# A change to a kernel

A Trainium2 kernel in raw Bass. Each change is traced through the code before it is run; then its result is given, and at the end why.

## The inputs

From the reference program:

~~~python
kernel_name = 'mk_xattn_ffn_d4_seqx_r8_1cff67'
~~~

The reference program's inputs, by name, type and shape:

~~~text
x: float32 [2, 256, 512]
ctx_4096: float32 [2, 512, 512]
mask_BxSxS2_ff0: float32 [2, 256, 512]
mask_SxS2_bk0: bool [256, 512]
L0_xattn_wq: float32 [512, 4096]
L0_xattn_wk: float32 [512, 1024]
L0_xattn_wv: float32 [512, 1024]
L0_xattn_wo: float32 [4096, 512]
L0_ffn_w12: float32 [1024, 512]
L0_ffn_b12: float32 [1024]
L0_ffn_w3: float32 [512, 512]
L0_ffn_b3: float32 [512]
L1_xattn_Wq: float32 [1536, 512]
L1_xattn_Wk: float32 [384, 512]
L1_xattn_Wv: float32 [384, 512]
L1_xattn_Wo: float32 [512, 1536]
L1_ffn_W_base: float32 [512, 512]
L1_ffn_b_base: float32 [512]
L1_ffn_W_router: float32 [8, 512]
L1_ffn_b_router: float32 [8]
L1_ffn_lora_A: float32 [8, 512, 16]
L1_ffn_lora_B: float32 [8, 16, 512]
L2_xattn_Wq: float32 [512, 4096]
L2_xattn_Wk: float32 [512, 512]
L2_xattn_Wv: float32 [512, 512]
L2_xattn_Wo: float32 [4096, 512]
L2_ffn_A: float32 [64, 16, 512]
L2_ffn_B: float32 [64, 512, 16]
L2_ffn_Wr: float32 [64, 512]
L3_xattn_w_q: float32 [512, 512]
L3_xattn_w_k: float32 [128, 512]
L3_xattn_w_v: float32 [128, 512]
L3_xattn_w_out: float32 [512, 512]
L3_ffn_W1: float32 [2048, 512]
L3_ffn_b1: float32 [2048]
L3_ffn_W2: float32 [512, 2048]
L3_ffn_b2: float32 [512]
~~~

## The kernel

This version passes the check below. Parts that the changes do not touch are left out, as marked.

~~~python
from contextlib import ExitStack
import numpy as np
import concourse.bass as bass
from concourse import mybir
ALU = mybir.AluOpType
ACT = mybir.ActivationFunctionType
AX = mybir.AxisListType
F32 = mybir.dt.float32
F32R = mybir.dt.float32r
BF16 = mybir.dt.bfloat16
F16 = mybir.dt.float16
U8 = mybir.dt.uint8
P = 128
B, SQ, SK, D = 2, 256, 512, 512
T = B * SQ
C = B * SK
DK = D // P
TT = T // P
HG = 4
# ... lines 20 to 22 left out
FFN_H = 2048
# ... lines 24 to 30 left out
        self.scale = float(hd) ** -0.5
        self.packed = hd == 96
        self.ahead = self_keys
        self.qt = 3 if self.packed else HG
# ... lines 35 to 38 left out
TILES = 2 * B * HG
UNITS = B * HG
P_SCALE, V_SCALE = 2.0 ** 15, 2.0 ** 14
V_LEAST = 1e-30
PIPE = TILES + 4
def program(nc, A, out):
    ctx = ExitStack()
    with ctx:
# ... lines 47 to 49 left out
        def at(name, shape, dt, kb):
            return nc.alloc_sbuf_tensor_at(name, shape, dt, offset=base + int(kb * KB))
        def sem(name):
            return ctx.enter_context(nc.semaphore(name))
# ... lines 54 to 57 left out
        W = {"q": [at("wq_hi", [P, 4, 512], F32R, 64), at("wq_lo", [P, 4, 512], F32R, 72)],
# ... lines 59 to 63 left out
        ident = at("ident", [P, P], F32, 116)
# ... lines 65 to 70 left out
        nmax = at("nmax", [P, TILES], F32, 116.8125)
        rsum = at("rsum", [P, TILES], F32, 116.875)
        rinv = at("rinv", [P, TILES], F32, 116.9375)
        R0 = 117.5
# ... lines 75 to 79 left out
        def attention_space(l):
# ... lines 81 to 88 left out
            s.q = [[take(f"q{i}_{n}", [P, HG, T], F32R) for n in ("hi", "lo")] for i in range(2)]
            s.k = [take("k_hi", [P, B, l.keys], F32R), take("k_lo", [P, B, l.keys], F32R)]
            s.v = take("v", [P, B, 2 * l.kt, l.hd], F16)
            s.pt = take("pt", [P, 3, 2, 2 * l.kt, P], F16)
            s.ab = take("ab", [P, 3, 2, l.keys], F16)
            s.vs = take("vs", [P, B, l.keys], F32)
            s.vab = take("vab", [P, B, 2, l.keys], F16)
            if l.rope:
                s.cos, s.sin = take("cos", [P, SK], F32), take("sin", [P, SK], F32)
                s.ra, s.rb = take("ra", [P, 2, 512], F32), take("rb", [P, 2, 512], F32)
                s.mask = take("mask", [P, TT, SK], F32)
# ... lines 100 to 111 stand in the diff
        l3o = at("l3_o", [P, 2, SQ], F32, R0 + 86)
        l3r = at("l3_r", [P, 2, SQ], F32, R0 + 88)
        vmax = at("v_max", [P, B, 2], F32, 117.03125)
        vlim = at("v_limit", [P, B], F32, 117.0625)
        vdiv = at("v_divisor", [P, B], F32, 117.09375)
        vrec = at("v_inverse", [P, 2, B], F32, 117.125)
        vout = at("v_out_scale", [P, 2, B], F32, 117.15625)
# ... lines 119 to 150 left out
        HT = FFN_H // P
        q_w2 = at("q_w2", [P, HT, D], BF16, 32)
        q_w1 = [at(f"q_w1_{i}", [P, 2, FFN_H], BF16, kb) for i, kb in enumerate((48, 96))]
# ... lines 154 to 158 left out
        q_b1 = at("q_b1", [P, HT], F32, 61.25)
# ... lines 160 to 174 left out
        w1_ints = nc.dram_tensor("first_weight_rounded", (P, DK, FFN_H), BF16, kind="Internal").ap()
        w2_ints = nc.dram_tensor("second_weight_rounded", (P, HT, D), BF16, kind="Internal").ap()
# ... lines 177 to 187 left out
        ps_s = ctx.enter_context(nc.psum_tensor("ps_s", [P, 4, 512], F32))
        ps_t = [ctx.enter_context(nc.psum_tensor(f"ps_t{i}", [P, 512], F32)) for i in range(3)]
        ps_o = ctx.enter_context(nc.psum_tensor("ps_o", [P, 512], F32))
        turn_banks = [ps_t[0], ps_t[1], ps_t[2], ps_o]
        ring = [ps_s[:, i, :] for i in range(4)]
# ... lines 193 to 195 left out
        s_lay = sem("layer_consts_in")
# ... lines 197 to 208 left out
        w_in = {r: sem(f"w_{r}_in") for r in ("q", "kv", "o", "f")}
        w_rdy = {r: sem(f"w_{r}_split") for r in ("q", "kv", "o", "f")}
# ... lines 211 to 244 left out
        s_wout = [sem("even_rounded_rows_stored"), sem("odd_rounded_rows_stored")]
        s_wback = [sem("first_weight_rounded_in"), sem("second_weight_rounded_in")]
        s_out = sem("stored")
# ... lines 248 to 252 left out
        START = {}
# ... lines 254 to 286 left out
        def load(sp, role, n, src, before, parts=P, cols=512, tiles=4):
            if before is not None:
                sp.wait_ge(w_rdy[before[0]], before[1] * 8)
            sp.dma_start(RAW[role][0:parts, 0:tiles, 0:cols], src).then_inc(w_in[role], 16)
# ... lines 291 to 301 left out
        def split(pool, role, n, used, piece, parts=P, cols=512, flat=False):
# ... lines 303 to 306 left out
            w, hi, lo = (a[:, :, :].rearrange("p a n -> p (a n)")[:, piece * cols:(piece + 1) * cols] if flat else
# ... lines 308 to 429 left out
        def hi_act(e, dst, src, g, scale=1.0):
            e.wait_ge(g_full, g + 1)
            e.activation(dst, src, ACT.Copy, scale=scale).then_inc(g_hi, 1)
        def lo_dve(e, dst, hi, src, hin, scale=1.0):
# ... lines 434 to 573 left out
        row_maxima, row_rounding = RowMaxima(), RowRounding()
        class Attention:
# ... lines 576 to 592 left out
                def job(name, g, slots):
                    kind, i = name[0].lower(), int(name[1])
                    j = Job(len(self.jobs), kind, g, i, name[0].isupper(), slots[-1])
                    self.jobs.append(j)
                    for part, k in enumerate(slots):
                        self.parts.setdefault(k, []).append((j, part))
                    self.ended.setdefault(j.end, []).append(j)
# ... lines 600 to 852 left out
            def bank(self, j):
                return (ring[3] if self.l.rope else ps_t[0][:, :], ps_t[2][:, :])[j.n % 2]
# ... lines 855 to 993 left out
                def attend(u):
                    b = u // HG % B
                    if u % HG == 0 and u // UNITS % l.kv_every == 0:
                        e.wait_ge(s_vT[b], 16 * (c.sets + u // UNITS // l.kv_every + 1))
                    for t in (2 * u, 2 * u + 1):
                        n = c.tile + t
                        e.wait_ge(s_pT[n % 3], 16 * (n // 3 + 1))
                    if u >= 1:
                        e.wait_ge(s_olo, c.unit + u)
                    o = ps_o[0:hd, 0:SQ].rearrange("p (t q) -> p t q", t=2)
                    for kk in range(l.kt):
                        mm = passes(e, o, [sp.v[:, b, part + kk, :] for part in (0, l.kt)],
                                    [sp.pt[:, u % 3, :, part + kk, :] for part in (0, l.kt)], kk == 0, kk == l.kt - 1)
                    mm.then_inc(s_pv, 1)
# ... lines 1008 to 1018 left out
            def act(self, e):
                l, c, sp = self.l, self.c, self.s
                hd = l.hd
                for k in self.slots:
# ... lines 1023 to 1044 left out
                    for kv, b in self.sets.get(k, ()):
# ... lines 1046 to 1048 left out
                        e.activation(sp.vab[0:hd, b, 0, :], sp.vs[0:hd, b, :], ACT.Copy,
                                     scale=vrec[0:hd, kv % 2, b:b + 1]).then_inc(s_va, 1)
                    if 0 <= k < self.N:
                        i = k % TILES
                        e.wait_ge(s_max, c.tile + k + 1)
                        e.activation(self.scores_out(k), self.scores_out(k), ACT.Exp, bias=nmax[:, i:i + 1],
                                     scale=-1.0 if l.rope else 1.0, accum_out=rsum[:, i:i + 1]).then_inc(s_exp, 1)
                    if self.rounding:
                        self.rounding.act_spread(e, k, self.row_piece_at, self.row_bank)
                    for j in self.ended.get(k - 2, ()):
                        if j.rope is not None:
                            e.wait_ge(s_ra, j.rope + 1)
                            e.activation(self.qk_tile(j, 0), sp.ra[:, j.rope % 2, :], ACT.Copy,
                                         scale=l.scale if j.kind == "q" else 1.0).then_inc(g_hi, 1)
                    u = self.unit_at(k)
                    if u is not None:
                        kv, b = u // UNITS // l.kv_every, u // HG % B
                        e.wait_ge(s_pv, c.unit + u + 1)
                        e.activation(self.o_planes(u, hd)[0], ps_o[0:hd, 0:SQ], ACT.Copy,
                                     scale=vout[0:hd, kv % 2, b:b + 1]).then_inc(s_ohi, 1)
            def dve(self, e, link):
                l, c, sp = self.l, self.c, self.s
                hd = l.hd
                def largest(k):
                    g, i = k // TILES, k % TILES
                    b, qt = i // (2 * HG), i % 2
# ... lines 1075 to 1081 left out
                def values_scale(j):
                    e.wait_ge(s_kept, c.kept + j.kept + 1)
                    e.tensor_reduce(vmax[0:hd, j.i, int(j.own):int(j.own) + 1], self.kept(j), AX.X, ALU.max,
                                    apply_absolute_value=True).then_inc(g_free, 1)
# ... lines 1086 to 1184 left out
        s_f0e, s_f0s, s_f0hi, s_f0lo = (sem(f"f0_{n}") for n in ("exp", "bias_negated", "hi", "lo"))
# ... lines 1186 to 1195 left out
        def f0_pool(e):
            e.wait_ge(w_in["o"], c0.o * 16 + 16)
            e.wait_ge(g_full, c0.g - 4)
            for j in range(4):
                w, hi, lo = (a[:, :, j * P:(j + 1) * P] for a in (raw_big, *W["o"]))
# ... lines 1201 to 1225 left out
        def f0_act(e):
            for j in range(4):
# ... lines 1228 to 1231 left out
                e.activation(f0_e[:, j % 2, :], ring_of(2 * j, c0), ACT.Exp, bias=f0_nb[:, j:j + 1],
                             scale=-1.0).then_inc(s_f0e, 1)
# ... lines 1234 to 1337 left out
        def f2_pe(e):
# ... lines 1339 to 1355 left out
            for half, (role, n) in enumerate((("f", 2), ("o", c2.o + 2))):
                e.wait_ge(w_rdy[role], 8 * n)
# ... lines 1358 to 1367 left out
        def f2_act(e):
            for t in range(TT):
                e.wait_ge(s_f2m, 1)
                e.activation(f2_g[:, t, :], f2_s[:, t, :], ACT.Exp, bias=f2_nm[:, t:t + 1]).then_inc(s_f2e, 1)
            for half in range(2):
                turn_act(e, c2.g + 9 + 4 * half, c2.hi + 4 * half, f2_h[half], banks_at(c2.g + 9 + 4 * half))
        def f2_dve(e, link):
            e.wait_ge(s_f2r, 1)
            e.tensor_copy(f2_tok[0:64, 0, 0, :], ps_t[0][0:64, :]).then_inc(s_f2c, 1)
# ... lines 1377 to 1400 left out
                                    ring_of(n, c2).rearrange("p (k r) -> p k r", r=16),
                                    f2_g[:, t, 32 * half:32 * half + 32].unsqueeze(2).to_broadcast([P, 32, 16]),
                                    ALU.mult).then_inc(g_free, 1)
            for half in range(2):
# ... lines 1405 to 1412 stand in the diff
                self.n, self.kind, self.blk, self.i, self.slots, self.end = n, kind, blk, i, slots, slots[-1]
                self.hi = None
            def bank(self):
                if self.n < 4 or self.n == 5:
                    return ring[self.n % 4 if self.n < 4 else 0]
                return ring[0] if self.n == L3_JOBS - 1 else ps_t[2][:, :]
        def l3_plan():
            jobs = []
# ... lines 1421 to 1427 stand in the diff
                job("q", 0, m, *([m - 7] * 4))
            in_quad("v", 1, 0, 0)
            in_quad("k", 1, 0, 1)
            for m in range(4):
                in_quad("q", 1, m, 3 + m)
            for blk in (2, 3):
                first = 8 * (blk - 1)
                in_quad("k", blk, 0, first)
                in_quad("o", blk - 2, 0, first + 2)
                in_quad("o", blk - 2, 1, first + 3)
                for m in range(4):
# ... lines 1439 to 1475 stand in the diff
            e.dma_start(raw_kv[:, :, 192:256], A["l3_wkv"][1][:, :, 128:192]).then_inc(w_in["kv"], 16)
            load(e, "q", c3.q, A["l3_wq"][0], ("o", c3.o))
            e.wait_ge(g_full, c2.g)
            e.dma_start(l3m8[:, :, :], A["l3_mask"]).then_inc(s_lay, 16)
            e.dma_start(l3sel[:, :], A["l3_sel"]).then_inc(s_lay, 16)
# ... lines 1481 to 1488 stand in the diff
                w = raw_kv[:, piece, 0:cols]
                hi, lo = W["kv"][0][:, piece, 0:cols], W["kv"][1][:, piece, 0:cols]
                e.tensor_tensor(hi, w, one[:, 0:1].to_broadcast([P, cols]), ALU.mult).then_inc(w_rdy["kv"], 1)
                e.wait_ge(w_rdy["kv"], 8 * (c3.kv + which) + 2 * piece + 1)
                e.tensor_tensor(lo, w, hi.bitcast(F32), ALU.subtract).then_inc(w_rdy["kv"], 1)
        def l3_pool_first(e):
            e.wait_ge(g_full, c2.g + 1)
# ... lines 1496 to 1502 stand in the diff
                    split_all(e, "o", c3.o, None)
                if k == 16:
                    e.wait_ge(s3["job_full"], find3["k", 1, 0].n + 1)
                    l3_split_kv(e, 1, 128)
                if k == 33:
                    e.wait_ge(s3["job_full"], find3["q", 1, 3].n + 1)
                if 33 <= k < 37:
                    split(e, "q", c3.q + 1, None, k - 33)
                if k == 82:
                    e.wait_ge(s3["job_full"], find3["o", 1, 1].n + 1)
                if 82 <= k < 86:
                    split(e, "o", c3.o + 1, None, k - 82)
                if k == 96:
                    e.wait_ge(s3["job_full"], find3["q", 3, 3].n + 1)
                if 96 <= k < 100:
                    split(e, "q", c3.q + 2, None, k - 96)
                if k % 8 == 1 and 0 <= k - 9 < N3:
                    u = (k - 9) // 8
# ... lines 1521 to 1535 stand in the diff
                    e.wait_ge(s3["scaled"], u + 1)
                    if blk >= 2:
                        e.wait_ge(s3["job_full"], find3["o", blk - 2, 1].n + 1)
                    e.tensor_tensor(hi, l3o[:, u % 2, :], one[:, 0:1].to_broadcast([P, SQ]), ALU.mult).then_inc(s3["ohi"], 1)
                    e.wait_ge(s3["ohi"], u + 1)
                    e.tensor_tensor(lo, l3o[:, u % 2, :], hi.bitcast(F32), ALU.subtract).then_inc(s3["olo"], 1)
                if k == 118:
                    norms[7].pool_half(e, 0)
# ... lines 1544 to 1549 stand in the diff
                    e.wait_ge(w_rdy["o"], 8 * (c3.o + j.blk // 2 + 1))
                e.wait_ge(s3["olo"], 4 * j.blk + part + 1)
                t = 2 * (j.blk % 2) + j.i
                mm = passes(e, o, planes(l3ot, slice(None), part, slice(t * P, (t + 1) * P)),
                            planes(W["o"], slice(None), part, slice(None)), part == 0, part == 3)
            elif j.kind == "q":
                b = j.blk % 2
                if part == 0:
                    e.wait_ge(w_rdy["q"], 8 * (c3.q + j.blk // 2 + 1))
# ... lines 1559 to 1562 left out
            else:
                b = j.blk % 2
                if part == 0:
                    e.wait_ge(w_rdy["kv"], 8 * (c3.kv + 1 + (j.kind == "k" and j.blk >= 2)))
                c = P if j.kind == "v" else 0
                mm = passes(e, o, planes(W["kv"], slice(None), part, slice(c, c + P)),
                            planes(cT, slice(None), part, slice(b * SK, (b + 1) * SK)), part == 0, part == DK - 1)
            if part == 3:
                mm.then_inc(s3["job_full"], 1)
        def l3_pe_first(e):
            for j in jobs3[0:2]:
                for part in range(4):
                    if part == 0:
                        last = c3.g - 8
# ... lines 1577 to 1612 stand in the diff
                if k % 4 == 0 and 0 <= k < N3:
# ... lines 1614 to 1643 stand in the diff
            def job_out(j):
                e.wait_ge(s3["job_full"], j.n + 1)
                if j.kind == "k":
                    if j.blk >= 2:
                        e.wait_ge(s3["S"], 32 * (j.blk - 1))
                    e.activation(l3y[j.blk % 2][0][:, :], j.bank(), ACT.Copy).then_inc(s3["job_hi"], 1)
                elif j.kind == "q":
                    if j.hi >= 2:
# ... lines 1652 to 1683 stand in the diff
                    c = k % TILES
# ... lines 1685 to 1692 stand in the diff
                    e.wait_ge(s3["job_hi"], j.hi + 1)
                    y = l3y[j.blk % 2]
                    e.tensor_tensor(y[1][:, :], j.bank(), y[0][:, :].bitcast(F32), ALU.subtract).then_inc(s3["job_out"], 1)
                elif j.kind == "q":
                    e.wait_ge(s3["job_hi"], j.hi + 1)
                    e.scalar_tensor_tensor(out=l3x[j.blk % 2][:, j.i, :], in0=j.bank()[:, 0:SQ], scalar=l3sel[:, 0:1],
                                           in1=l3t[:, j.hi % 2, :].bitcast(F32), op0=ALU.mult, op1=ALU.add)\
# ... lines 1700 to 1706 stand in the diff
                    if j.blk >= 2:
                        e.wait_ge(s3["job_out"], find3["o", j.blk - 2, j.i].n + 1)
                    e.tensor_tensor(x[:, t, :], j.bank(), x[:, t, :], ALU.add).then_inc(s3["job_out"], 1)
                    if j.blk >= 2 and t < TT - 1:
                        e.wait_ge(s3["job_out"], j.n + 1)
                        e.bn_stats(st[:, t, :], x[:, t, :])
            def largest(i):
# ... lines 1714 to 1722 stand in the diff
            e.tensor_scalar(l3selq[:, 0:1], l3sel[:, 1:2], 0.25, None, ALU.mult).then_inc(s3["sel"], 1)
            link(e.tensor_scalar(l3mask[:, :, :], l3m8[:, :, :], -1.0, -NEG, ALU.add, ALU.mult))
            job_out(jobs3[0])
            for k in slots3:
                if k == 122:
# ... lines 1728 to 1746 stand in the diff
                    e.wait_ge(s3["exp"], 8 * u + 8)
# ... lines 1748 to 1760 stand in the diff
                    e.wait_ge(s3["job_out"], find3["o", 2, 1].n + 1)
                    norms[7].dve_stats(e, link, 0)
            e.wait_ge(s3["job_out"], L3_JOBS)
        cf = START["f3"]
        s4 = {n: sem(f"f3_{n}") for n in ("x_mask", "x_kept",
                                         "out_full", "out_kept", "int_full", "int_out", "row_full", "row_out", "largest", "diag",
                                         "x_int", "summed", "masks", "h_scaled", "h_int", "h_int_dve", "kept_max", "magnitude", "x_magnitude", "hi", "lo", "used", "acc", "finished", "added", "dequantised", "outliers_added",
                                         "x_staged")}
        INT_BEHIND = {7: 0, 9: 1, 11: 2, 12: 3, 13: 4, 14: 5}
        EARLY = len(INT_BEHIND)
        DVE_TILES = (0, 3, 6, 9, 12, 15)
# ... lines 1772 to 1801 stand in the diff
                else:
                    e.wait_ge(s4["finished"], t + 1 - sum(p < t for p in POOL_OUT))
                e.dma_start(out[t // 2, t % 2 * P:(t % 2 + 1) * P, :], x[:, t, :]).then_inc(s_out, 16)
            e.wait_ge(s_out, 16 * TT)
        def f3_split(e, cc, piece):
            role = "qo"[cc % 2]
            n = (cf.q, cf.o)[cc % 2] + cc // 2
            if piece == 0:
                e.wait_ge(w_in[role], 16 * n + 16)
            w = raw_of(cc)[:, piece, :]
            hi, lo = W[role][0][:, piece, :], W[role][1][:, piece, :]
            e.tensor_tensor(hi, w, one[:, 0:1].to_broadcast([P, 512]), ALU.mult).then_inc(w_rdy[role], 1)
            e.wait_ge(w_rdy[role], 8 * n + 2 * piece + 1)
            e.tensor_tensor(lo, w, hi.bitcast(F32), ALU.subtract).then_inc(w_rdy[role], 1)
        def f3_pool(e):
            for cc in range(1, 8):
                if cc == 1:
                    e.wait_ge(s3["job_full"], L3_JOBS)
                elif cc < 6:
                    e.wait_ge(s4["out_full"], 4 * (cc - 1))
                else:
                    e.wait_ge(s4["used"], 4 * (cc - 5))
                for piece in range(4):
                    f3_split(e, cc, piece)
# ... lines 1826 to 1836 stand in the diff
                e.activation(xT[0][:, d, :], xF[:, d, :], ACT.Copy, scale=q_mo[:, d:d + 1]).then_inc(g_hi, 1)
            for d in range(DK):
                e.wait_ge(g_full, cf.g - 4 + d + 1)
                e.activation(xF[:, d, :], last_norm_banks[d], ACT.Copy).then_inc(s4["x_kept"], 1)
# ... lines 1841 to 1843 left out
        def f3_norm_dve(e, link):
            def lo(d):
                e.wait_ge(g_hi, START["ln7"].hi + d + 1)
                e.scalar_tensor_tensor(out=xT[1][:, d, :], in0=xF[:, d, :], scalar=q_mo[:, d:d + 1],
                                       in1=xT[0][:, d, :].bitcast(F32), op0=ALU.mult, op1=ALU.subtract).then_inc(g_free, 1)
# ... lines 1849 to 1856 left out
        def f3_pe(e):
# ... lines 1858 to 1861 left out
            def spread(o, scales):
# ... lines 1863 to 1865 left out
            def out_first(j):
                chunk, role = j // 4, "qo"[(j // 4) % 2]
                if j % 4 == 0:
                    e.wait_ge(w_rdy[role], 8 * ((cf.q, cf.o)[chunk % 2] + chunk // 2 + 1))
                if j >= 2:
                    e.wait_ge(s4["out_kept"], j - 1)
                for d in range(DK):
                    if j == 0:
                        e.wait_ge(g_free, cf.g - 3 + d)
# ... lines 1875 to 1877 left out
            def int_first(j):
                if j == 0:
                    e.wait_ge(s_wback[0], 32)
# ... lines 1881 to 1887 left out
            def out_second(hb):
                cc, role = 4 + hb // 4, "qo"[(hb // 4) % 2]
# ... lines 1890 to 2086 left out
        def _(e):
# ... lines 2088 to 2107 left out
        def _(e):
# ... lines 2109 to 2140 left out
        def _(e):
# ... lines 2142 to 2161 left out
        def _(e):
# ... lines 2163 to 2189 left out
        def _(e):
            links = [0]
            def link(ins):
                links[0] += 1
                ins.then_inc(s_link, 1)
                e.wait_ge(s_link, links[0])
# ... lines 2196 to 2257 left out
    a["l3_wq"] = groups(wq.T, 2)
# ... lines 2259 to 2262 left out
    lo = (np.arange(128) % 32 >= 16).astype(np.float32)
    a["l3_sel"] = np.stack([lo * np.float32(0.25), 1 - 2 * lo], 1).astype(np.float32)
    a["f3_w1"] = groups(i["L3_ffn_W1"].T, 4)
# ... lines 2266 to 2279 left out
    A = {k[3:]: nc.dram_tensor(k, v.shape, _mybir.dt.from_np(v.dtype), kind="ExternalInput").ap() for k, v in arrays.items()}
# ... lines 2281 to 2284 left out
~~~

## The check

Each version is built for the chip and then run in the instruction-level simulator with its race detector on. The run must end, and the outputs must be finite and agree with the reference within bounds. A version can fail by a data race, a semaphore race, a deadlock, NaN or inf, wrong values, a read of memory that it has not written, or a refusal by the build. The simulator fills memory that was never written with NaN and refuses most reads of bytes that still belong to an earlier tile.

## Change 1, to the kernel above

~~~diff
--- before.py
+++ after.py
@@ -100,12 +100,18 @@
             return s
         SP = {l.name: attention_space(l) for l in (L0, L1, L2)}
         l3x = [at(f"l3_x{i}", [P, 4, SQ], F32R, R0 + 4 * i) for i in range(2)]
-        l3pt = [[at(f"l3_pt{i}_{n}", [P, 4, SQ], F32R, R0 + 8 + 8 * i + 4 * j) for j, n in enumerate(("hi", "lo"))]
-                for i in range(2)]
-        l3p = at("l3_p", [P, 6, SK], F32, R0 + 24)
+        l3pt = [at(f"l3_pt{i}", [P, 2, 8, P], F16, R0 + 8 + 4 * i) for i in range(6)]
+        l3ab = [at(f"l3_ab{i}", [P, 2, SK], F16, R0 + kb) for i, kb in enumerate((66, 68, 70, 72, 32, 34))]
+        l3ones = at("l3_ones", [P, P], F32, R0 + 64)
+        l3diag = at("l3_diag", [P, P], F32, R0 + 64.5)
+        l3vmax = at("l3_vmax", [P, B], F32, R0 + 65)
+        l3vlim = at("l3_vlimit", [P, B], F32, R0 + 65.0625)
+        l3vdiv = at("l3_vdivisor", [P, B], F32, R0 + 65.125)
+        l3vrec = at("l3_vinverse", [P, B], F32, R0 + 65.1875)
+        l3vout = at("l3_vout_scale", [P, B], F32, R0 + 65.25)
         l3ot = [at(f"l3_ot_{n}", [P, 4, T], F32R, R0 + 36 + 8 * j) for j, n in enumerate(("hi", "lo"))]
         l3rb = at("l3_rb", [P, 2, 2, P], F32, R0 + 52)
-        l3v = [at(f"l3_v{i}", [P, 4, 640], F32R, R0 + 54 + 10 * i) for i in range(2)]
+        l3v = [at(f"l3_v{i}", [P, 4, 640], F16, R0 + 54 + 5 * i) for i in range(2)]
         l3mask = at("l3_mask", [P, 2, SK], F32, R0 + 74)
         l3y = [[at(f"l3_y{i}_{n}", [P, SK], F32R, R0 + 78 + 4 * i + 2 * j) for j, n in enumerate(("hi", "lo"))]
                for i in range(2)]
@@ -1405,8 +1411,10 @@
                 turn_dve(e, c2.g + 9 + 4 * half, c2.hi + 4 * half, f2_h[half], banks_at(c2.g + 9 + 4 * half))
             add_to_x(e, 17, c2, True)
         c3 = START["l3"]
-        s3 = {n: sem(f"l3_{n}") for n in ("S", "max", "exp", "rec", "T", "thi", "tlo", "pv", "spread", "scaled", "ohi", "olo", "zero", "sel",
+        s3 = {n: sem(f"l3_{n}") for n in ("S", "max", "exp", "first_part", "second_part", "rec", "aside", "aside_free", "vhi",
+                                         "vdiag", "vscale", "pv", "spread", "scaled", "ohi", "olo", "zero", "sel",
                                          "job_full", "job_hi", "job_out")}
+        s3_crossed = [sem(f"l3_probs_crossed_{i}") for i in range(6)]
         N3 = 4 * 32
         class Job3:
             def __init__(self, n, kind, blk, i, slots):
@@ -1421,7 +1429,7 @@
             def job(kind, blk, i, *slots):
                 jobs.append(Job3(len(jobs), kind, blk, i, slots))
             def in_quad(kind, blk, i, quad):
-                job(kind, blk, i, 4 * quad, 4 * quad, 4 * quad + 1, 4 * quad + 1)
+                job(kind, blk, i, 4 * quad + 2, 4 * quad + 2, 4 * quad + 3, 4 * quad + 3)
             job("k", 0, 0, *([-9] * 4))
             job("v", 0, 0, *([-8] * 4))
             for m in range(4):
@@ -1439,37 +1447,35 @@
                     in_quad("q", blk, m, first + 4 + m)
             in_quad("o", 2, 0, 26)
             in_quad("o", 2, 1, 28)
-            job("o", 3, 0, 128, 129, 130, 134)
-            job("o", 3, 1, 131, 132, 133, 134)
+            job("o", 3, 0, 128, 129, 130, 137)
+            job("o", 3, 1, 131, 132, 133, 137)
             for i, j in enumerate(j for j in jobs if j.kind in "kq"):
                 j.hi = i
             return jobs
         jobs3 = l3_plan()
         L3_JOBS = len(jobs3)
         find3 = {(j.kind, j.blk, j.i): j for j in jobs3}
-        slots3 = range(-7, 136)
+        slots3 = range(-7, 139)
         steps3, ended3 = {}, {}
         for j in jobs3:
             for part, k in enumerate(j.slots):
                 steps3.setdefault(k, []).append((j, part))
             ended3.setdefault(j.end, []).append(j)
-        pieces3, piece_at3, lo_count3 = [], {}, []
+        aside3, aside_bank = {}, ps_o[:, SQ:512]
         for k in slots3:
+            for at_k, piece in ((-5, ("max", 0)), (6, ("max", 1))):
+                if k == at_k:
+                    aside3[piece] = len(aside3)
             if k % 32 == 4 and 0 <= k < N3:
-                piece_at3["v", k // 32] = len(pieces3)
-                pieces3.append("v")
+                aside3["v", k // 32] = len(aside3)
             if k % 8 == 2 and 0 <= k - 10 < N3:
-                piece_at3["r", (k - 10) // 8] = len(pieces3)
-                pieces3.append("r")
-            if 0 <= k - 2 < N3:
-                piece_at3["t", k - 2] = len(pieces3)
-                pieces3.append("t")
-        for p in range(len(pieces3)):
-            lo_count3.append(sum(x != "r" for x in pieces3[:p + 1]))
+                aside3["r", (k - 10) // 8] = len(aside3)
         def l3_tile(i):
             return i // 32, i // 8 % 4, i // 4 % 2 * 2 + i % 2, i // 2 % 2
         def l3_unit(i):
             return i // 4 * 2 + i % 2
+        def l3_bank(i):
+            return (ring[0], ring[1], ring[2], ring[3], ps_t[0][:, :], ps_t[1][:, :])[i % 6]
         def l3_sp(e):
             e.wait_ge(w_rdy["kv"], 8 * c3.kv)
             e.dma_start(raw_kv[:, :, 0:192], A["l3_wkv"][0]).then_inc(w_in["kv"], 16)
@@ -1481,8 +1487,20 @@
             e.wait_ge(w_rdy["kv"], 8 * (c3.kv + 1))
             e.dma_start(raw_kv[:, :, 0:128], A["l3_wkv"][1][:, :, 0:128]).then_inc(w_in["kv"], 16)
             load(e, "o", c3.o, A["l3_wo"][0], ("q", c3.q + 1))
-            load(e, "q", c3.q + 1, A["l3_wq"][1], ("o", c3.o + 1))
-            load(e, "o", c3.o + 1, A["l3_wo"][1], ("q", c3.q + 2))
+            for k in range(1, N3 + 1):
+                i = k - 1
+                u = l3_unit(i)
+                e.wait_ge(s3["second_part"], i + 1)
+                if u >= 6:
+                    e.wait_ge(s3["pv"], u - 5)
+                e.dma_start_transpose(l3pt[u % 6][:, l3_tile(i)[3], :, :], l3ab[i % 6][:, :, :].rearrange("p a n -> p (a n)"))\
+                    .then_inc(s3_crossed[i % 6], 16)
+                if k == 10:
+                    load(e, "q", c3.q + 1, A["l3_wq"][1], ("o", c3.o + 1))
+                if k == 40:
+                    load(e, "o", c3.o + 1, A["l3_wo"][1], ("q", c3.q + 2))
+                if k in F3_LOADS_AT:
+                    f3_sp_ahead(e, F3_LOADS_AT.index(k))
         def l3_split_kv(e, which, cols):
             e.wait_ge(w_in["kv"], 16 * c3.kv + (32 if which == 0 else 48))
             for piece in range(4):
@@ -1496,7 +1514,8 @@
             l3_split_kv(e, 0, 256)
             split_all(e, "q", c3.q, c2.g + 5)
             for par in range(2):
-                e.memset(l3v[par][:, :, :].rearrange("p t c -> p (t c)").bitcast(F32), 0.0).then_inc(s3["zero"], 1)
+                e.memset(l3v[par][:, :, :].rearrange("p t c -> p (t c)"), 0.0).then_inc(s3["zero"], 1)
+            e.memset(l3ones[:, :], 1.0).then_inc(s3["zero"], 1)
         def l3_pool(e):
             for k in slots3:
                 if k == 0:
@@ -1521,15 +1540,15 @@
                     c = u % 2 * 8
                     e.wait_ge(s3["rec"], u + 1)
                     if u >= 2:
-                        e.wait_ge(s3["T"], piece_at3["r", u - 2] + 1)
+                        e.wait_ge(s3["aside"], aside3["r", u - 2] + 1)
                     for qt in range(2):
                         last = e.tensor_tensor(l3rb[:, u % 2, qt, :].rearrange("p (a b r) -> p a b r", b=2, r=32),
                                                rinv[:, c:c + 8].rearrange("p (a t b) -> p t a b", t=2, b=2)[:, qt, :, :].unsqueeze(3)
                                                .to_broadcast([P, 2, 2, 32]),
                                                one[:, 0:1].unsqueeze(2).unsqueeze(3).to_broadcast([P, 2, 2, 32]), ALU.mult)
                     last.then_inc(s3["spread"], 1)
-                if k % 8 == 5 and 0 <= k - 13 < N3:
-                    u = (k - 13) // 8
+                if k % 8 == 0 and 0 <= k - 16 < N3:
+                    u = (k - 16) // 8
                     blk, m, _, _ = l3_tile(8 * u)
                     b = blk % 2
                     hi, lo = [a[:, m, b * SQ:(b + 1) * SQ] for a in l3ot]
@@ -1544,6 +1563,8 @@
         def l3_project(e, j, part):
             if part == 0 and j.n >= 4:
                 e.wait_ge(s3["job_out"], {4: 0, 5: 1, L3_JOBS - 1: j.n - 1}.get(j.n, j.n) or 1)
+            if part == 0 and j.n == L3_JOBS - 1:
+                e.wait_ge(s3["second_part"], N3)
             o = j.bank()
             if j.kind == "o":
                 if part == 0:
@@ -1577,36 +1598,36 @@
                         e.wait_ge(g_free, last + (j.n - last) % 4 + 1)
                     l3_project(e, j, part)
         def l3_pe(e):
-            def take_turn_bank(p):
-                if p >= 2:
-                    if pieces3[p - 2] == "r":
-                        e.wait_ge(s3["thi"], p - 1)
-                    else:
-                        e.wait_ge(s3["tlo"], lo_count3[p - 2])
-                return ps_t[p % 2]
+            def take_aside(p):
+                if p:
+                    e.wait_ge(s3["aside_free"], p)
+                return aside_bank
             def scores(quad, qt):
                 blk, m, g0, _ = l3_tile(4 * quad)
                 if qt == 0 and quad % 2 == 0:
                     e.wait_ge(s3["job_out"], max(6, find3["q", blk, m].n + 1))
-                if quad:
-                    e.wait_ge(s3["max"], 4 * quad - 2 + 2 * qt)
+                pair = 2 * quad + qt
+                if pair >= 3:
+                    e.wait_ge(s3["second_part"], 2 * (pair - 3) + 2)
                 for gi in range(2):
                     r = slice(32 * (g0 + gi), 32 * (g0 + gi) + 32)
                     for y in range(2):
-                        mm = e.matmul(ring[2 * qt + gi], l3x[blk % 2][r, m, qt * P:(qt + 1) * P], l3y[blk % 2][y][r, :],
+                        mm = e.matmul(l3_bank(2 * pair + gi), l3x[blk % 2][r, m, qt * P:(qt + 1) * P], l3y[blk % 2][y][r, :],
                                       start=y == 0, stop=y == 1)
                         if y == 1:
                             mm.then_inc(s3["S"], 1)
             def attend(u):
                 blk, m, g, _ = l3_tile(u // 2 * 4 + u % 2)
                 if u % 16 == 0:
-                    e.wait_ge(s3["tlo"], lo_count3[piece_at3["v", blk]])
-                e.wait_ge(s3["tlo"], lo_count3[piece_at3["t", u // 2 * 4 + 2 + u % 2]])
+                    e.wait_ge(s3["aside_free"], aside3["v", blk] + 1)
+                for i in (u // 2 * 4 + u % 2, u // 2 * 4 + u % 2 + 2):
+                    e.wait_ge(s3_crossed[i % 6], 16 * (i // 6 + 1))
                 if g == 0 and u:
                     e.wait_ge(s3["scaled"], u // 4)
                 for k in range(4):
                     for y in range(2):
-                        mm = e.matmul(ps_o[:, 0:SQ], l3v[blk % 2][:, k, g * P:(g + 1) * P], l3pt[u % 2][y][:, k, :],
+                        mm = e.matmul(ps_o[:, 0:SQ].rearrange("p (t q) -> p t q", t=2), l3v[blk % 2][:, k, g * P:(g + 1) * P],
+                                      l3pt[u % 6][:, :, 4 * y + k, :],
                                       start=g == 0 and k == 0 and y == 0, stop=g == 3 and k == 3 and y == 1)
                 mm.then_inc(s3["pv"], 1)
             for k in slots3:
@@ -1614,30 +1635,28 @@
                     scores(k // 4, 1)
                 if k % 32 == 4 and 0 <= k < N3:
                     blk = k // 32
-                    o = take_turn_bank(piece_at3["v", blk])
+                    o = take_aside(aside3["v", blk])
                     r = slice(64 * (blk // 2), 64 * (blk // 2) + 64)
                     e.wait_ge(s3["job_out"], find3["v", blk % 2, 0].n + 1)
                     for t in range(4):
                         mm = e.transpose(o[:, t * 64:(t + 1) * 64], l3vs[r, blk % 2, t * P:(t + 1) * P], ident[r, r])
-                    mm.then_inc(s3["T"], 1)
+                    mm.then_inc(s3["aside"], 1)
+                if k in (-5, 6):
+                    b = int(k == 6)
+                    o = take_aside(aside3["max", b])
+                    e.wait_ge(s3["vdiag"], b + 1)
+                    e.matmul(o[:, 0:P], l3ones[:, :], l3diag[:, :], start=True, stop=True).then_inc(s3["aside"], 1)
                 if k % 8 == 2 and 0 <= k - 10 < N3:
                     u = (k - 10) // 8
-                    o = take_turn_bank(piece_at3["r", u])
+                    o = take_aside(aside3["r", u])
                     e.wait_ge(s3["spread"], u + 1)
                     for qt in range(2):
                         mm = e.transpose(o[:, qt * P:(qt + 1) * P], l3rb[:, u % 2, qt, :], ident[:, :])
-                    mm.then_inc(s3["T"], 1)
-                if k % 4 >= 2 and 0 <= k - 6 < N3:
-                    attend((k - 6) // 4 * 2 + k % 2)
+                    mm.then_inc(s3["aside"], 1)
+                if k % 4 in (1, 2) and 0 <= k - 9 < N3:
+                    attend((k - 9) // 4 * 2 + (k - 1) % 4)
                 for j, part in steps3.get(k, ()):
                     l3_project(e, j, part)
-                if 0 <= k - 2 < N3:
-                    i = k - 2
-                    o = take_turn_bank(piece_at3["t", i])
-                    e.wait_ge(s3["exp"], i + 1)
-                    for kk in range(4):
-                        mm = e.transpose(o[:, kk * P:(kk + 1) * P], l3p[:, i % 6, kk * P:(kk + 1) * P], ident[:, :])
-                    mm.then_inc(s3["T"], 1)
                 if k % 4 == 1 and 0 <= k + 3 < N3:
                     scores((k + 3) // 4, 0)
         def l3_act(e):
@@ -1652,32 +1671,24 @@
                         e.wait_ge(s3["job_out"], jobs3[j.n - 2].n + 1)
                     e.activation(l3t[:, j.hi % 2, :], j.bank()[:, 0:SQ], ACT.Copy, scale=l3selq[:, 0:1]).then_inc(s3["job_hi"], 1)
             e.wait_ge(s3["sel"], 1)
-            e.wait_ge(s3["zero"], 2)
+            e.wait_ge(s3["zero"], 3)
             job_out(jobs3[0])
             for k in slots3:
                 if k % 32 == 5 and 0 <= k < N3:
                     blk = k // 32
-                    p = piece_at3["v", blk]
-                    e.wait_ge(s3["T"], p + 1)
+                    e.wait_ge(s3["aside"], aside3["v", blk] + 1)
+                    e.wait_ge(s3["vscale"], blk % 2 + 1)
                     if blk >= 2:
                         e.wait_ge(s3["pv"], 16 * (blk - 1))
                     e.activation(l3v[blk % 2][:, :, :].rearrange("p t (g c) -> p t g c", c=160)[:, :, :, 0:16],
-                                 ps_t[p % 2][:, 0:256].rearrange("p (t g d) -> p t g d", t=4, d=16), ACT.Copy).then_inc(s3["thi"], 1)
+                                 aside_bank[:, 0:256].rearrange("p (t g d) -> p t g d", t=4, d=16), ACT.Copy,
+                                 scale=l3vrec[:, blk % 2:blk % 2 + 1]).then_inc(s3["vhi"], 1)
                 if k % 8 == 3 and 0 <= k - 11 < N3:
                     u = (k - 11) // 8
-                    p = piece_at3["r", u]
-                    e.wait_ge(s3["T"], p + 1)
+                    e.wait_ge(s3["aside"], aside3["r", u] + 1)
                     if u >= 2:
                         e.wait_ge(s3["scaled"], u - 1)
-                    e.activation(l3r[:, u % 2, :], ps_t[p % 2][:, 0:SQ], ACT.Copy).then_inc(s3["thi"], 1)
-                if 0 <= k - 3 < N3:
-                    i = k - 3
-                    p, u, qt = piece_at3["t", i], l3_unit(i), l3_tile(i)[3]
-                    e.wait_ge(s3["T"], p + 1)
-                    if u >= 2:
-                        e.wait_ge(s3["pv"], u - 1)
-                    e.activation(l3pt[u % 2][0][:, :, qt * P:(qt + 1) * P],
-                                 ps_t[p % 2][:, :].rearrange("p (k q) -> p k q", q=P), ACT.Copy).then_inc(s3["thi"], 1)
+                    e.activation(l3r[:, u % 2, :], aside_bank[:, 0:SQ], ACT.Copy).then_inc(s3["aside_free"], 1)
                 for j in ended3.get(k - 1, ()):
                     job_out(j)
                 if 0 <= k < N3:
@@ -1685,8 +1696,12 @@
                     e.wait_ge(s3["max"], k + 1)
                     if k >= TILES:
                         e.wait_ge(s3["rec"], k // 8 - 1)
-                    e.activation(l3p[:, k % 6, :], l3p[:, k % 6, :], ACT.Exp, bias=nmax[:, c:c + 1], scale=-1.0,
-                                 accum_out=rsum[:, c:c + 1]).then_inc(s3["exp"], 1)
+                    o = l3_bank(k)
+                    e.activation(o, o, ACT.Exp, bias=nmax[:, c:c + 1], scale=-1.0, accum_out=rsum[:, c:c + 1]).then_inc(s3["exp"], 1)
+                    if k >= 6:
+                        e.wait_ge(s3_crossed[k % 6], 16 * (k // 6))
+                    e.wait_ge(s3["exp"], k + 1)
+                    e.activation(l3ab[k % 6][:, 0, :], o, ACT.Copy, scale=P_SCALE).then_inc(s3["first_part"], 1)
         def l3_dve(e, link):
             def job_out(j):
                 if j.kind == "k":
@@ -1700,7 +1715,12 @@
                         .then_inc(s3["job_out"], 1)
                 elif j.kind == "v":
                     e.wait_ge(s3["job_full"], j.n + 1)
+                    at = slice(j.blk, j.blk + 1)
+                    link(e.tensor_reduce(l3vmax[:, at], j.bank(), AX.X, ALU.max, apply_absolute_value=True))
                     e.tensor_copy(l3vs[:, j.blk, :], j.bank()).then_inc(s3["job_out"], 1)
+                    if j.blk:
+                        e.wait_ge(s3["aside"], aside3["max", 0] + 1)
+                    e.tensor_scalar(l3diag[:, :], ident[:, :], l3vmax[:, at], None, ALU.mult).then_inc(s3["vdiag"], 1)
                 else:
                     t = 2 * (j.blk % 2) + j.i
                     e.wait_ge(s3["job_full"], j.n + 1)
@@ -1714,9 +1734,8 @@
                 _, _, _, qt = l3_tile(i)
                 c = i % TILES
                 e.wait_ge(s3["S"], i + 1)
-                if i >= 6:
-                    e.wait_ge(s3["T"], piece_at3["t", i - 6] + 1)
-                e.tensor_tensor_reduce(out=l3p[:, i % 6, :], in0=ring[i % 4], in1=l3mask[:, qt, :],
+                o = l3_bank(i)
+                e.tensor_tensor_reduce(out=o, in0=o, in1=l3mask[:, qt, :],
                                        scale=-1.0, scalar=F32_MAX, op0=ALU.add, op1=ALU.min,
                                        accum_out=nmax[:, c:c + 1]).then_inc(s3["max"], 1)
             e.wait_ge(s_lay, LAY["l3"])
@@ -1728,19 +1747,28 @@
                     norms[7].dve_scale(e, 0)
                 if 0 <= k < N3:
                     largest(k)
+                if 0 <= k - 1 < N3:
+                    i = k - 1
+                    a, b = (l3ab[i % 6][:, part, :] for part in (0, 1))
+                    e.wait_ge(s3["first_part"], i + 1)
+                    e.scalar_tensor_tensor(out=b, in0=l3_bank(i), scalar=P_SCALE, in1=a, op0=ALU.mult, op1=ALU.subtract)\
+                        .then_inc(s3["second_part"], 1)
+                if k in (-4, 7):
+                    at = slice(int(k == 7), int(k == 7) + 1)
+                    e.wait_ge(s3["aside"], aside3["max", at.start] + 1)
+                    e.tensor_reduce(l3vlim[:, at], aside_bank[:, 0:P], AX.X, ALU.max).then_inc(s3["aside_free"], 1)
+                    e.wait_ge(s3["aside_free"], aside3["max", at.start] + 1)
+                    link(e.tensor_scalar(l3vlim[:, at], l3vlim[:, at], V_LEAST, None, ALU.max))
+                    e.tensor_scalar(l3vout[:, at], l3vlim[:, at], 1.0 / (P_SCALE * V_SCALE), None, ALU.mult)
+                    link(e.tensor_scalar(l3vdiv[:, at], l3vlim[:, at], 1.0 / V_SCALE, None, ALU.mult))
+                    e.reciprocal(l3vrec[:, at], l3vdiv[:, at]).then_inc(s3["vscale"], 1)
                 if k % 32 == 5 and 0 <= k < N3:
-                    p = piece_at3["v", k // 32]
-                    v = l3v[k // 32 % 2][:, :, :].rearrange("p t (g c) -> p t g c", c=160)
-                    e.wait_ge(s3["thi"], p + 1)
-                    e.tensor_tensor(v[:, :, :, 16:32], ps_t[p % 2][:, 0:256].rearrange("p (t g d) -> p t g d", t=4, d=16),
-                                    v[:, :, :, 0:16].bitcast(F32), ALU.subtract).then_inc(s3["tlo"], 1)
-                if 0 <= k - 3 < N3:
-                    i = k - 3
-                    p, qt = piece_at3["t", i], l3_tile(i)[3]
-                    pt = [a[:, :, qt * P:(qt + 1) * P] for a in l3pt[l3_unit(i) % 2]]
-                    e.wait_ge(s3["thi"], p + 1)
-                    e.tensor_tensor(pt[1], ps_t[p % 2][:, :].rearrange("p (k q) -> p k q", q=P), pt[0].bitcast(F32),
-                                    ALU.subtract).then_inc(s3["tlo"], 1)
+                    blk = k // 32
+                    v = l3v[blk % 2][:, :, :].rearrange("p t (g c) -> p t g c", c=160)
+                    e.wait_ge(s3["vhi"], blk + 1)
+                    e.scalar_tensor_tensor(out=v[:, :, :, 16:32], in0=aside_bank[:, 0:256].rearrange("p (t g d) -> p t g d", t=4, d=16),
+                                           scalar=l3vrec[:, blk % 2:blk % 2 + 1], in1=v[:, :, :, 0:16],
+                                           op0=ALU.mult, op1=ALU.subtract).then_inc(s3["aside_free"], 1)
                 if k % 8 == 0 and 0 <= k - 8 < N3:
                     u = (k - 8) // 8
                     c = u % 2 * 8
@@ -1748,13 +1776,15 @@
                     if u >= 2:
                         e.wait_ge(s3["spread"], u - 1)
                     e.reciprocal(rinv[:, c:c + 8], rsum[:, c:c + 8]).then_inc(s3["rec"], 1)
-                if k % 8 == 4 and 0 <= k - 12 < N3:
-                    u = (k - 12) // 8
+                if k % 8 == 7 and 0 <= k - 15 < N3:
+                    u = (k - 15) // 8
+                    b = l3_tile(8 * u)[0] % 2
                     e.wait_ge(s3["pv"], 4 * u + 4)
-                    e.wait_ge(s3["thi"], piece_at3["r", u] + 1)
+                    e.wait_ge(s3["aside_free"], aside3["r", u] + 1)
                     if u >= 2:
                         e.wait_ge(s3["olo"], u - 1)
-                    e.tensor_tensor(l3o[:, u % 2, :], ps_o[:, 0:SQ], l3r[:, u % 2, :], ALU.mult).then_inc(s3["scaled"], 1)
+                    e.scalar_tensor_tensor(out=l3o[:, u % 2, :], in0=ps_o[:, 0:SQ], scalar=l3vout[:, b:b + 1], in1=l3r[:, u % 2, :],
+                                           op0=ALU.mult, op1=ALU.mult).then_inc(s3["scaled"], 1)
                 for j in ended3.get(k - 1, ()):
                     job_out(j)
                 if k == 117:
@@ -1772,30 +1802,35 @@
         POOL_OUT = (0, 2)
         def raw_of(cc):
             return RAW["f"] if cc >= 2 and cc % 2 == 0 else RAW["o"]
+        F3_LOADS_AT = (72, 88, 102)
+        def f3_load_chunk(e, cc):
+            src = A["f3_w1"][cc] if cc < 4 else A["f3_w2"][cc - 4]
+            e.dma_start(raw_of(cc)[:, :, :], src).then_inc(w_in["qo"[cc % 2]], 16)
+        def f3_sp_ahead(e, step):
+            if step == 0:
+                e.wait_ge(s3["job_full"], find3["k", 3, 0].n + 1)
+                e.dma_start(q_b1[:, :], A["f3_b1"]).then_inc(s_lay, 16)
+                for stored in s_wout:
+                    e.wait_ge(stored, 8 * row_rounding.pieces)
+                for i in range(2):
+                    e.dma_start(q_w1[i][:, :, :], w1_ints[:, 2 * i:2 * i + 2, :]).then_inc(s_wback[0], 16)
+            elif step == 1:
+                e.wait_ge(w_rdy["o"], 8 * cf.o)
+                f3_load_chunk(e, 0)
+                e.dma_start(q_w2[:, :, :], w2_ints).then_inc(s_wback[1], 16)
+            else:
+                e.wait_ge(w_rdy["q"], 8 * (cf.q + 1))
+                f3_load_chunk(e, 1)
         def f3_sp(e):
-            def load_chunk(cc):
-                src = A["f3_w1"][cc] if cc < 4 else A["f3_w2"][cc - 4]
-                e.dma_start(raw_of(cc)[:, :, :], src).then_inc(w_in["qo"[cc % 2]], 16)
-            e.wait_ge(s3["job_full"], find3["k", 3, 0].n + 1)
-            e.dma_start(q_b1[:, :], A["f3_b1"]).then_inc(s_lay, 16)
-            for stored in s_wout:
-                e.wait_ge(stored, 8 * row_rounding.pieces)
-            for i in range(2):
-                e.dma_start(q_w1[i][:, :, :], w1_ints[:, 2 * i:2 * i + 2, :]).then_inc(s_wback[0], 16)
-            e.wait_ge(w_rdy["o"], 8 * cf.o)
-            load_chunk(0)
-            e.dma_start(q_w2[:, :, :], w2_ints).then_inc(s_wback[1], 16)
-            e.wait_ge(w_rdy["q"], 8 * (cf.q + 1))
-            load_chunk(1)
             e.wait_ge(g_full, cf.g)
-            load_chunk(2)
+            f3_load_chunk(e, 2)
             e.dma_start(q_b2[:, :], A["f3_b2"]).then_inc(s_lay, 16)
             e.wait_ge(w_rdy["o"], 8 * (cf.o + 1))
-            load_chunk(3)
+            f3_load_chunk(e, 3)
             for cc in range(4, 8):
                 role = "qo"[cc % 2]
                 e.wait_ge(w_rdy[role], 8 * ((cf.q, cf.o)[cc % 2] + cc // 2))
-                load_chunk(cc)
+                f3_load_chunk(e, cc)
             for t in range(TT):
                 if t in POOL_OUT:
                     e.wait_ge(s4["added"], POOL_OUT.index(t) + 1)
@@ -1826,11 +1861,10 @@
             for i, t in enumerate(POOL_OUT):
                 e.wait_ge(s4["dequantised"], i + 1)
                 e.tensor_tensor(x[:, t, :], x[:, t, :], q_c[:, t, :], ALU.add).then_inc(s4["added"], 1)
-        out_bank = [ps_t[1 - piece_at3["t", N3 - 1] % 2][:, :], ps_t[piece_at3["t", N3 - 1] % 2][:, :]]
+        out_bank = [ps_t[0][:, :], ps_t[1][:, :]]
         int_bank = [ps_t[2][:, :], ps_o[:, :]]
         acc_i = [ps_t[0][:, :], ps_t[1][:, :], ps_t[2][:, :], ps_o[:, :]]
-        last_turn = piece_at3["t", N3 - 1] % 2
-        last_norm_banks = [ring[1], ring[2], ring[3], ps_t[last_turn][:, :]]
+        last_norm_banks = [ring[1], ring[2], ring[3], ps_t[1][:, :]]
         def f3_norm_act(e):
             def hi(d):
                 e.wait_ge(s4["x_mask"], 2 * d + 2)
~~~

### Trace

1. The hunks in order.
 - Buffers: `l3p` goes. `l3pt` becomes six F16 [P,2,8,P] tiles. `l3ab` (six F16 slots), `l3ones`, `l3diag` and five small vectors arrive. `l3v` becomes F16.
 - Semaphores: T, thi and tlo go. first_part, second_part, aside, aside_free, vhi, vdiag, vscale and six `s3_crossed` come.
 - Plan: `in_quad` moves two slots later, the last jobs end at 137, and `slots3` runs to 138. `aside3` numbers the pieces of `aside_bank = ps_o[:, SQ:512]`. `l3_bank` rotates over six banks.
 - SP: DMA transposes run in a loop, with later loads and three `f3_sp_ahead` steps inside it.
 - Pool: F16 zeroing, the ones, and shifted slots.
 - PE: asides, rotated scores, attend at `k % 4 in (1, 2)`; probability transposes removed.
 - ACT and DVE: exp in place in PSUM, two F16 parts, value scaling, shifted output scaling.
 - f3: loads moved to SP steps, `out_bank` and `last_norm_banks` fixed.

2. SBUF, in KiB from R0. `l3x` 0–8, `l3pt` 8–32 (2·8·128·2 B = 4 KiB each), `l3ab` 32–36 and 66–74 (2 KiB each), `l3ot` 36–52, `l3rb` 52–54, `l3v` 54–64 (4·640·2 B = 5 KiB each), ones 64–64.5, diag 64.5–65, vectors 65–65.26, `l3mask` 74–78. Nothing overlaps within this list. No space is added beyond the old range.

3. Score banks. Tile i is `2 * pair + gi`, bank i % 6. Pair 3 holds tiles 6 and 7 and waits `second_part` ≥ 2, so tiles 0 and 1 have been read for the last time. The last pair, 63, waits 122 (tiles 120 and 121) ✓. Within a tile, the order is S (PE), max (DVE, in place), exp (ACT, in place), `e.wait_ge(s3["exp"], k + 1)`, first part (ACT), then second part (DVE) behind `first_part`. Each bank has one owner at a time. The VectorE operation takes one PSUM input and writes fp32 to PSUM, which is legal. The second part takes one PSUM and one SBUF tensor.

4. Crossings. Tile 0: second_part 1, SP transposes `l3ab[0]` into `l3pt[0][:, 0]`. Tile 6 reuses `l3ab[0]`: ACT waits `s3_crossed[0]` ≥ 16. Thus each slot semaphore has one DMA in flight, as the Trainium skill's DMA page requires. Unit 6 reuses `l3pt[0]` behind pv ≥ 1, so unit 0 has been read. Attend(0) waits for tiles 0 and 2; attend(63) for tiles 125 and 127, each `16 * (i // 6 + 1)` ✓.

5. Could SP stall the pipeline?
 - At k=10 it waits for the Pool's early split of o.
 - At k=40 it needs the Pool q split of slots 33–36, which needs tiles far below 39.
 - At k=72 it needs job k,3,0 at slots 66–67.
 - At k=88 it needs Pool slots 82–85; job o,1,1 ends at 79.
 - At k=102 it needs Pool slots 96–99, behind q,3,3 at 94–95, whose nearby attend(43) needs tile 87.
 All of those tiles are already issued. No cycle appears.

6. Asides count: max0=0 (k=-5), v0=1 (k=4), max1=2 (k=6), r0=3 (k=10). Each piece raises `aside_free` once, and `take_aside(p)` waits for p. Two engines increment it, yet piece p cannot start before all earlier ones ended, so no semaphore race follows. vdiag 1 comes from DVE slot -7, vdiag 2 from slot 4, and vscale precedes `vhi`. `l3diag` is rewritten only after aside max0. The end closes too: pv 64 at slot 134, scaled 16 at 135, olo at 136, last job at 137.

7. Does `aside_bank` share a bank with a live writer? `ps_o` is [P, 512] F32, exactly one 2 KiB bank. Attend writes `ps_o[:, 0:SQ]`; asides occupy columns 256–511 of the same bank on all partitions. At PE slot 9, attend(0) runs with start. At slot 10, r0's two transposes go to the aside half, the last with `.then_inc(s3["aside"], 1)`; then `attend((k - 9) // 4 * 2 + (k - 1) % 4)` is attend(1).

8. What holds attend(1) back while r0 is read? Its waits are `s3_crossed` for tiles 1 and 3; the `scaled` wait applies only where g == 0, and the `aside_free` wait only where `u % 16 == 0`. ACT at slot 11 waits `aside` ≥ 4 and issues `e.activation(l3r[:, u % 2, :], aside_bank[:, 0:SQ], ACT.Copy)`. Nothing orders this read against attend(1) or attend(2), whose waits concern tiles crossed earlier by DMA. So TensorE writes while ScalarE reads the same bank and quadrants. The Trainium skill's PSUM page says this raises PSUM_COLLISION even at disjoint columns, that reads come back wrong, and that guarding must be by bank.

9. Does it recur? r pieces come at k=18, 26, … 130, each between attend g=0 and g=1. Piece v1 at k=36 follows attend(13) at slot 34; ACT and DVE read it at their slot 37 while PE does attend(14). The DVE `scaled` read itself is safe: the next attend with g=0 waits for it, and the next aside is behind that attend.

10. A second matter in the same bank: attend opens with `start=g == 0 and k == 0 and y == 0` and closes at g == 3, so the accumulation covers PE slots 9, 10, 13 and 14. The r0 transposes fall inside it. The PSUM page says a `first_mm` write clears written-bits for the whole 2 KiB bank in its quadrants. If `e.transpose` carries that flag, attend(1) overwrites; its `l3v` slice is zero outside columns 32–63, so partitions 0–31 lose unit 0's result. The flag is set inside the builder and is not printed, so this is likely rather than shown.

11. Remaining places: F16 ranges hold (2^15 · 1 and values bounded by 2^14, both below 65504). `l3vout` undoes both scales. `ring[0]` for the last job waits `second_part` N3.

12. Weighing: slots, semaphores and layout close. The shared `ps_o` bank does not. The unordered ACT read against PE writes is met at PE slot 10 and does not depend on a hidden flag; the cleared written-bits would give wrong values on a chip. The forecast is a PSUM bank conflict, with wrong values as the runner-up.

Verdict before the run: it fails with a data race (chance of passing: 27 in 100).

### Result

The version failed with a data race.

~~~text
PsumBankConflict: PSUM bank conflict (core 0): DVE READ(ps_o) and the earlier PE WRITE(ps_o) both use PSUM bank 7, partitions 0-31, and nothing orders them: the earlier instruction is PE instruction #7767 and engine DVE is only synchronized with PE instructions through #7746.
Prior Instruction I-13939 :  PE Matmult out=[dt.float32@ps_o_set:[[512, 128], [1, 256]]] in=[dt.float16@l3_pt0_117_set+256:[[2048, 128], [1024, 2], [1, 128]], dt.float16@l3_v0_139_set+1280:[[2560, 128], [1, 128]]] start_tensor_calc=False stop_tensor_calc=False tile_size=(128, 128) tile_position=(0, 0) 
Current Instruction I-24388 : DVE TensorReduce wait:S[l3_aside]>=3 out=[dt.float32@l3_vlimit_132_set+1:[[2, 128], [1, 1]]] in=[dt.float32@ps_o_set+256:[[512, 128], [1, 128]]] op=AluOpType.max axis=AxisListType.X  update:S[l3_aside_free]++1
~~~

## Trying a fix

Step 7 names the shared bank, but the pair reported is not the one of step 8. The DVE reduce waits `l3_aside` >= 3, so it reads piece `max` 1. The PE write reads `l3_pt0`+256 and `l3_v0`+1280: attend(0), k=2. attend(0) waits only `aside_free` >= `aside3["v", 0]` + 1 = 2, while freeing `max` 1 gives 3. Every `r` piece, and `v` pieces 1 to 3, also fall between attends of one accumulation. Moving the asides into `ps_o` set this off. A repair that leaves the asides in `ps_o` must keep them outside each group of four attends, behind `scaled` of the group before, and hold g == 0 until the last aside is freed. A wait alone at attend(1) would leave transposes inside the accumulation. So `v` moves to slots 8 mod 32 and `r` to 1 mod 8.

~~~diff
--- before.py
+++ after.py
@@ -1467,8 +1467,8 @@
                 if k == at_k:
                     aside3[piece] = len(aside3)
-            if k % 32 == 4 and 0 <= k < N3:
+            if k % 32 == 8 and 0 <= k < N3:
                 aside3["v", k // 32] = len(aside3)
-            if k % 8 == 2 and 0 <= k - 10 < N3:
-                aside3["r", (k - 10) // 8] = len(aside3)
+            if k % 8 == 1 and 0 <= k - 9 < N3:
+                aside3["r", (k - 9) // 8] = len(aside3)
         def l3_tile(i):
             return i // 32, i // 8 % 4, i // 4 % 2 * 2 + i % 2, i // 2 % 2
@@ -1599,7 +1599,9 @@
                     l3_project(e, j, part)
         def l3_pe(e):
-            def take_aside(p):
+            def take_aside(p, groups=0):
                 if p:
                     e.wait_ge(s3["aside_free"], p)
+                if groups:
+                    e.wait_ge(s3["scaled"], groups)
                 return aside_bank
             def scores(quad, qt):
@@ -1619,6 +1621,6 @@
             def attend(u):
                 blk, m, g, _ = l3_tile(u // 2 * 4 + u % 2)
-                if u % 16 == 0:
-                    e.wait_ge(s3["aside_free"], aside3["v", blk] + 1)
+                if g == 0:
+                    e.wait_ge(s3["aside_free"], aside3["r", u // 4] + 1)
                 for i in (u // 2 * 4 + u % 2, u // 2 * 4 + u % 2 + 2):
                     e.wait_ge(s3_crossed[i % 6], 16 * (i // 6 + 1))
@@ -1634,7 +1636,7 @@
                 if k % 4 == 0 and 0 <= k < N3:
                     scores(k // 4, 1)
-                if k % 32 == 4 and 0 <= k < N3:
+                if k % 32 == 8 and 0 <= k < N3:
                     blk = k // 32
-                    o = take_aside(aside3["v", blk])
+                    o = take_aside(aside3["v", blk], 4 * blk)
                     r = slice(64 * (blk // 2), 64 * (blk // 2) + 64)
                     e.wait_ge(s3["job_out"], find3["v", blk % 2, 0].n + 1)
@@ -1647,7 +1649,7 @@
                     e.wait_ge(s3["vdiag"], b + 1)
                     e.matmul(o[:, 0:P], l3ones[:, :], l3diag[:, :], start=True, stop=True).then_inc(s3["aside"], 1)
-                if k % 8 == 2 and 0 <= k - 10 < N3:
-                    u = (k - 10) // 8
-                    o = take_aside(aside3["r", u])
+                if k % 8 == 1 and 0 <= k - 9 < N3:
+                    u = (k - 9) // 8
+                    o = take_aside(aside3["r", u], u)
                     e.wait_ge(s3["spread"], u + 1)
                     for qt in range(2):
@@ -1675,5 +1677,5 @@
             job_out(jobs3[0])
             for k in slots3:
-                if k % 32 == 5 and 0 <= k < N3:
+                if k % 32 == 9 and 0 <= k < N3:
                     blk = k // 32
                     e.wait_ge(s3["aside"], aside3["v", blk] + 1)
@@ -1763,5 +1765,5 @@
                     link(e.tensor_scalar(l3vdiv[:, at], l3vlim[:, at], 1.0 / V_SCALE, None, ALU.mult))
                     e.reciprocal(l3vrec[:, at], l3vdiv[:, at]).then_inc(s3["vscale"], 1)
-                if k % 32 == 5 and 0 <= k < N3:
+                if k % 32 == 9 and 0 <= k < N3:
                     blk = k // 32
                     v = l3v[blk % 2][:, :, :].rearrange("p t (g c) -> p t g c", c=160)
~~~

The asides now run as `max` 0, `max` 1, `v` 0, `r` 0, and each later one starts after the previous group's `scaled`. Each group starts after its `r` piece is freed, so no reader meets a PE write and no transpose splits an accumulation. The new risk is deadlock: PE slot 8u+9 waits for ACT slot 8u+11, which needs tiles to 8u+10; PE issued those to 8u+11 by slot 8u+8. Faults in left-out f3 waits may still show. Chance of passing: 77 in 100.

The patched version failed with a data race.

~~~text
RaceCondition: Single-core race (core 0)
READ(st_64) without proper synchronization with prior op WRITE(st_64) which is DVE instruction #2788, but this READ is only synchronized with DVE instructions through #2787.
Prior Instruction I-25005 : DVE BNStats wait:S[l3_job_out]>=28 out=[dt.float32@st_64_set+6:[[24, 128], [1, 6]]] in=[dt.float32@x_49_set+512:[[2048, 128], [1, 512]]] 
Current Instruction I-25012 : DVE BNStatsAggregate out=[dt.float32@mv_65_set+2:[[8, 128], [1, 2]]] in=[dt.float32@st_64_set+6:[[24, 128], [1, 6]]]  update:S[dve_chain]++1
~~~

### A second try, on top of the first

The `ps_o` conflict no longer shows; a fault later in the DVE stream does. `BNStats` (prior, DVE #2788) writes `st`+6, which is `st[:, 1, :]`, for job o,2,1. `BNStatsAggregate` (current) reads it, ordered only through #2787, likely the `job_out` update just before. `in_quad` moved that job from slots 112 and 113 to 114 and 115, so its `job_out` runs at DVE slot 116, one slot before `norms[7].dve_stats(e, link, 0)` at 117. The wait on `job_out` there counts the add, not the unsignalled `bn_stats`. Slot 117's `largest(117)` and second part 116 wait on PE and ACT work that does not follow #2788. Tile 0 is covered by the next job's count, tile 2 by the last job's. A repair can let DVE wait for its own `bn_stats`; `link` at the write holds wherever the slots fall.

~~~diff
--- before.py
+++ after.py
@@ -1732,5 +1732,5 @@
                     if j.blk >= 2 and t < TT - 1:
                         e.wait_ge(s3["job_out"], j.n + 1)
-                        e.bn_stats(st[:, t, :], x[:, t, :])
+                        link(e.bn_stats(st[:, t, :], x[:, t, :]))
             def largest(i):
                 _, _, _, qt = l3_tile(i)
~~~

`link` gives `bn_stats` an increment and waits for it, so the aggregate at slot 117 is ordered behind `st` tile 1. The wait is for a DVE instruction already issued, so it cannot deadlock, and `link` keeps its own count. The main risk is a third fault in the last norm or the f3 phase, where waits are left out and the run had not come to an end. The layout and the score banks there look closed. Chance of passing: 75 in 100.

The patched version passed the check.

The run confirms both patches together; neither `link` nor the move of the `v` and `r` pieces was proven alone, and the patched version was not run on a chip. The patches cure both faults. They give up the overlap of asides with a group's attends: `attend` at g == 0 now waits for ACT's `l3r` copy. `link` also holds tiles 0 and 2, which later counts already covered. The link to #2787 rested on an inference, marked likely.

## Why change 1 failed

The first rule stands in the message and in the Trainium skill's PSUM page: two engines may not touch one bank and quadrant unordered, whatever the columns. The page states wrong reads and an error there, so a run on the chip goes wrong when the two overlap. Before the change `take_turn_bank` kept the small pieces in `ps_t[0]` and `ps_t[1]`, and `attend` had `ps_o` to itself.

The second fault has its own rule. The Trainium skill's VectorE page says that program order alone does not make a read after a write safe on that engine, and the race detector asks for a wait that covers the writer. `e.bn_stats` carried no increment. The page's stale reads were measured with nothing between the two instructions, and one VectorE instruction in between removed them. Here `largest(117)` and second part 116 stand in between, so the runs do not show that a chip would read `st` stale. Before the change the job ended two slots earlier, so the write stood at DVE slot 114. Slot 117 then waited on `thi` for tile 114, whose transpose on PE had waited on the `tlo` of tile 112, which DVE gave at slot 115, after the write.

The trace in hindsight. Step 8 decided it: `aside_bank` shares `ps_o` with `attend`, and no wait orders r0's reader before the next attend. It named r0's ACT read against attend(1); the message names max1's DVE read against attend(0). The r0 and v1 pairs have the same gap in the code, but their conflict was not run.

Step 12 expects the conflict at PE slot 10, in the ACT read; the run stopped earlier, at attend(0) of PE slot 9. Step 12 is false in "slots, semaphores and layout close": the moved slots left the `st` write without a wait that covers it. Step 9's list of recurrences omits max1.

Step 10 rested on a hidden transpose flag, as it said. The runs leave that open; the patched version cannot have it, since no aside falls inside a group of four attends. Step 5 found no cycle, and the failing runs do not test that to the end; the patched version leaves the SP loop as it is and ran to the end.

Step 1 recorded that `in_quad` moves two slots later, but no step followed the moved o,2,1 job to the `st` read at DVE slot 117. The first failure hid that race.

To carry over. When a change moves small transposes or reductions into the unused columns of an accumulator's PSUM bank, check for each reader on another engine that the next matmul into that bank and quadrant is ordered after that reader, by its own increment or a later one that implies it, not by an earlier one. When it also moves jobs to later slots, check that each result they write without an increment is still covered by a wait before its reader.
